# A change to a kernel

A Trainium2 kernel in raw Bass. Each change is traced through the code before it is run; then its result is given, and at the end why.

## The inputs

From the reference program:

~~~python
kernel_name = 'mk_flamingo_gated_d1_seqx_r2_1c6727'
~~~

The reference program's inputs, by name, type and shape:

~~~text
x: float32 [4, 1024, 512]
ctx_1024: float32 [4, 64, 512]
g_xattn: float32 [1]
g_ffn: float32 [1]
L0_xattn_w_q: float32 [512, 1024]
L0_xattn_w_k: float32 [512, 1024]
L0_xattn_w_v: float32 [512, 1024]
L0_xattn_w_o: float32 [1024, 512]
L0_ffn_w_gate: float32 [1536, 512]
L0_ffn_w_up: float32 [1536, 512]
L0_ffn_w_down: float32 [512, 1536]
~~~

## The kernel

This version passes the check below. Parts that the changes do not touch are left out, as marked.

~~~python
from contextlib import ExitStack
import concourse.bass as bass
from concourse import mybir
F32 = mybir.dt.float32
F32R = mybir.dt.float32r
I16 = mybir.dt.int16
U16 = mybir.dt.uint16
ALU = mybir.AluOpType
ACT = mybir.ActivationFunctionType
X = mybir.AxisListType.X
RMAX = bass.bass_isa.ReduceOp.max
P = 128
B, S, H = 4, 1024, 512
# ... lines 14 to 17 left out
TOK = B * S
KT = H // P
PAIRS = HEADS // 2
IT = I // P
QT = TOK // P
BQ = S // P
FT = TOK // 512
# ... lines 25 to 32 left out
def at(sem, base, n):
    assert n + LEAD[sem.name] >= 1, (sem.name, n)
    return sem, base + (n + LEAD[sem.name])
# ... lines 36 to 39 left out
def flamingo_block(nc, x, ctx, g_xattn, g_ffn, w_q, w_k, w_v, w_o, w_gate, w_up, w_down, out):
    xf = x.rearrange("b s d -> (b s) d")
    cf = ctx.rearrange("b s d -> (b s) d")
    of = out.rearrange("b s d -> (b s) d")
    wsc = [[nc.dram_tensor(f"w{n}_{part}", (P, IT * 512), F32).ap() for part in ("hi", "lo")]
           for n in ("gate", "up", "down")]
    x1_d = nc.dram_tensor("x1_d", (TOK, H), F32).ap()
    xn_d = nc.dram_tensor("xn_d", (TOK, H), F32).ap()
    xq_d = nc.dram_tensor("xq_d", (FT, P, KT * 512), I16).ap()
    gate_d = nc.dram_tensor("gate_d", (QT, P, IT * P), F32).ap()
    up_d = nc.dram_tensor("up_d", (QT, P, IT * P), F32).ap()
    w_src = [w_gate.rearrange("(r c p) k -> r c p k", r=ROUNDS, p=P),
             w_up.rearrange("(r c p) k -> r c p k", r=ROUNDS, p=P),
             w_down.rearrange("(r p) (c k) -> r c p k", p=P, c=3)]
    with ExitStack() as top:
        phase_sems = []
        def sb(scope, name, shape, dt):
            return scope.enter_context(nc.sbuf_tensor(name, shape, dt))
        def pb(scope, name, n=512):
            return scope.enter_context(nc.psum_tensor(name, [P, n], F32))
        def sem(name, lead=0):
            s = nc.alloc_semaphore(name=name)
            LEAD[s.name] = lead
            phase_sems.append(s)
            return s
# ... lines 65 to 68 left out
        mk = (nc, sb, pb, sem, phase_sems)
        ident = sb(top, "ident", [P, P], F32)
# ... lines 71 to 74 left out
        gmx = sb(top, "gmx", [P, 2, FT * IT], F32)
        umx = sb(top, "umx", [P, FT * IT], F32)
        fmx = sb(top, "fmx", [P, 8], F32)
        pmx = sb(top, "pmx", [P, 16], F32)
        sci = sb(top, "sci", [P, 2], I16)
        scu = sb(top, "scu", [P, 2], U16)
        (TG_X, TG_F, RAW_X, RAW_F, S_X, INV_X, S_G, INV_G, S_U, INV_U, C_F, S_F2, S_O, C_O, C_OUT,
         T0, T1, T2, T3, T4, AMAX, GPOS, GNEG, AP2, AN2) = [sc[:, n:n + 1] for n in range(25)]
        with ExitStack() as att:
            wqT = sb(att, "wqT", [P, PAIRS, H], F32)
            wo = sb(att, "wo", [P, PAIRS, H], F32)
            kT = sb(att, "kT", [P, PAIRS, B * CK], F32)
            vT = sb(att, "vT", [P, PAIRS, B * CK], F32)
            prepare(mk, cf, w_q, w_k, w_v, w_o, g_xattn, g_ffn, w_src[0], wsc[0], ident, mask, half,
                    (TG_X, TG_F, RAW_X, RAW_F), wqT, wo, kT, vT)
# ... lines 90 to 105 stand in the diff
        self.R = R
        self.w = [sb(ph, f"{tag}w{n}", [P, 512], F32) for n in range(NJ)]
        self.q = [sb(ph, f"{tag}q{n}", [P, 512], I16) for n in range(NJ)]
        self.d = [sb(ph, f"{tag}d{n}", [P, 512], F32) for n in range(NJ)]
        self.hi = [sb(ph, f"{tag}hi{n}", [P, 512], F32R) for n in range(NJ)]
        self.lo = [sb(ph, f"{tag}lo{n}", [P, 512], F32R) for n in range(NJ)]
        self.mx = sb(ph, f"{tag}mx", [P, NJ, NBLK], F32)
        self.s = sb(ph, f"{tag}s", [P, NJ, NBLK], F32)
        self.inv = sb(ph, f"{tag}inv", [P, NJ, NBLK], F32)
        self.bank = [pb(ph, f"{tag}bank{n}") for n in range(banks)]
        self.loaded = [sem(f"{tag}_loaded{n}") for n in range(NJ)]
        self.stored = [sem(f"{tag}_stored{n}", 32) for n in range(NJ)]
# ... lines 118 to 120 left out
        self.deq_done, self.turned, self.lo_done = sem(f"{tag}_deq", NJ), sem(f"{tag}_turned", NJ), sem(f"{tag}_lo", NJ)
# ... lines 122 to 125 left out
def job_load(sp, J, i, q, src):
    sp.wait_ge(*at(J.deq_done, J.R * i, q - NJ + 1))
    sp.sem_inc(J.apart, 1)
    sp.dma_start(J.w[q % NJ][:, :], src).then_inc(J.loaded[q % NJ], 16)
def job_scale(dve, J, i, q):
    n = q % NJ
    dve.wait_ge(*at(J.loaded[n], 16 * (J.R // NJ) * i, 16 * (q // NJ + 1)))
# ... lines 133 to 141 left out
def job_integer(dve, J, i, q):
# ... lines 143 to 146 left out
    dve.wait_ge(*at(J.turned, J.R * i, q - NJ + 1))
# ... lines 148 to 152 left out
    for kt in range(4):
        mm = pe.transpose(J.bank[m][:, kt * P:(kt + 1) * P], J.d[n][:, kt * P:(kt + 1) * P], ident[:, :])
    mm.then_inc(J.turned, 1)
def job_hi(act, J, i, q):
    n, m = q % NJ, q % len(J.bank)
    act.wait_ge(*at(J.stored[n], 32 * (J.R // NJ) * i, 32 * (q // NJ)))
    act.wait_ge(*at(J.turned, J.R * i, q + 1))
    act.activation(J.hi[n][:, :], J.bank[m][:, :], ACT.Copy).then_inc(J.hi_done, 1)
def job_lo(dve, J, i, q):
    n, m = q % NJ, q % len(J.bank)
    dve.wait_ge(*at(J.stored[n], 32 * (J.R // NJ) * i, 32 * (q // NJ)))
    dve.wait_ge(*at(J.hi_done, J.R * i, q + 1))
    dve.tensor_tensor(J.lo[n][:, :], J.bank[m][:, :], J.hi[n][:, :].bitcast(F32), ALU.subtract).then_inc(J.lo_done, 1)
def job_store(sp, J, i, q, dsts):
    n = q % NJ
    sp.wait_ge(*at(J.lo_done, J.R * i, q + 1))
    for part, dst in zip((J.hi[n], J.lo[n]), dsts):
        src = part[:, :].bitcast(F32)
        if len(dst.shape) == 3:
            src = src.rearrange("p (i h) -> p i h", h=P)
        sp.dma_start(dst, src).then_inc(J.stored[n], 16)
def by_input(w, r, c):
    return [d[:, bass.ds(r * (3 * 512) + c * 512, 512)] for d in w]
def prepare(mk, cf, w_q, w_k, w_v, w_o, g_xattn, g_ffn, w_src, w_dst, ident, mask, half, cols, wqT, wo, kT, vT):
    nc, sb, pb, sem, sems = mk
    TG_X, TG_F, RAW_X, RAW_F = cols
    with ExitStack() as ph:
# ... lines 180 to 184 left out
        JR = 3
        NJOBS = JR * ROUNDS
        J = Jobs(mk, ph, "pj", JR, 3)
# ... lines 188 to 190 left out
        ctx_in, wo_in, g_in = (sem(n) for n in ("ctx_in", "wo_in", "g_in"))
        wq_in, wk_in, wv_in = ([sem(f"{n}_in{r}") for r in range(2)] for n in ("wq", "wk", "wv"))
# ... lines 193 to 197 left out
        def _(sp):
# ... lines 199 to 215 left out
            for n in range(NJ):
                sp.wait_ge(*at(J.stored[n], 0, 32 * NJOBS // NJ))
            sp.wait_ge(wo_in, 16)
        @block.gpsimd
        def _(pool):
            head_starts(pool, sems)
            pool.memset(ident[:, :], 0.0).then_inc(const_set, 1)
# ... lines 223 to 234 left out
        def _(act):
            act.dma_start(RAW_X, g_xattn.unsqueeze(0).to_broadcast([P, 1])).then_inc(g_in, 16)
            act.dma_start(RAW_F, g_ffn.unsqueeze(0).to_broadcast([P, 1])).then_inc(g_in, 16)
            for kt in range(2):
                act.wait_ge(ctxT_ps, kt + 1)
                act.activation(cT[:, 2 * kt:2 * kt + 2, :].rearrange("p a b -> p (a b)"), pw[kt][:, :],
                               ACT.Copy).then_inc(ctxT_sb, 1)
            act.wait_ge(g_in, 32)
            act.activation(TG_X, RAW_X, ACT.Tanh).then_inc(tanh_done, 1)
            act.activation(TG_F, RAW_F, ACT.Tanh).then_inc(tanh_done, 1)
            with act.Fori(0, ROUNDS) as r:
                for a in range(2):
                    act.wait_ge(wqT_ps, 2 * r + a + 1)
                    act.activation(wqT[:, bass.ds(2 * r + a, 1), :].rearrange("p a b -> p (a b)"), pw[a][:, :],
                                   ACT.Copy).then_inc(wqT_sb, 1)
                job_hi(act, J, r, 0)
                act.wait_ge(k_ps, r + 1)
                act.activation(kT[:, bass.ds(2 * r, 2), :].rearrange("p a b -> p (a b)"), pk[:, :],
                               ACT.Copy).then_inc(k_sb, 1)
                job_hi(act, J, r, 1)
                act.wait_ge(v_ps, r + 1)
                act.activation(vT[:, bass.ds(2 * r, 2), :].rearrange("p a b -> p (a b)"), pv[:, :],
                               ACT.Copy).then_inc(v_sb, 1)
# ... lines 258 to 306 left out
def attend(mk, xf, x1_d, xn_d, ident, mask, half, xmx, TG_X, cols, wqT, wo, kT, vT):
    nc, sb, pb, sem, sems = mk
    S_X, INV_X, T0, T1 = cols
    with ExitStack() as ph:
# ... lines 311 to 318 left out
        xh = [sb(ph, f"xh{n}", [P, H], F32R) for n in range(2)]
        xl = [sb(ph, f"xl{n}", [P, H], F32R) for n in range(2)]
# ... lines 321 to 368 left out
        def _(sp):
            for j in range(BQ):
                sp.dma_start(xin[j][:, :], xf[j * P:(j + 1) * P, :]).then_inc(x_in[j], 16)
            def step(b, k, have):
                j = k - 3
                if have(j):
# ... lines 375 to 380 left out
                    sp.dma_start(xn_d[bass.ds(S * b + j * P, P), :], x2[n][:, :]).then_inc(x2_out[n], 16)
# ... lines 382 to 411 left out
        def _(act):
            def diagonal(b, ahead):
                for bd, t, s in ((kbd, kT, kbd_set), (vbd, vT, vbd_set)):
                    for a in range(2):
                        rows = slice(a * 64, a * 64 + 64)
                        act.activation(bd[rows, :, a * 64:a * 64 + 64], t[rows, :, bass.ds(CK * b + CK * ahead, CK)],
                                       ACT.Copy).then_inc(s, 1)
            def step(b, k, have):
# ... lines 420 to 422 left out
                if have(k - 2):
# ... lines 424 to 426 left out
                    act.activation(pTh[:, :], pT[:, :], ACT.Copy).then_inc(pTh_done, 1)
# ... lines 428 to 431 left out
                def high():
                    if have(k + 1):
                        j = k + 1
                        act.wait_ge(*tile(xT_ps, b, j))
                        act.wait_ge(*tile(s_ps, b, j - 2))
                        act.activation(xh[j % 2][:, :], pX[:, :], ACT.Copy).then_inc(xh_done, 1)
                if which != 0:
                    high()
                for n in range(8) if which is not None else ():
                    act.wait_ge(*at(ch_ps, NCH * b, NCH * ahead + 8 * which + n + 1))
                    if which == 0:
                        act.activation(Ah[:, n // 2, (n % 2) * 512:(n % 2 + 1) * 512], pT[:, (n % 2) * 512:(n % 2 + 1) * 512],
                                       ACT.Copy, scale=SCALE).then_inc(ch_hi, 1)
                    else:
                        act.activation(Vh[:, n, :], pT[:, (n % 2) * 512:(n % 2 + 1) * 512], ACT.Copy).then_inc(ch_hi, 1)
# ... lines 447 to 452 left out
        def _(dve):
            def chunk_low(b, ahead, which, n):
                dve.wait_ge(*at(ch_hi, NCH * b, NCH * ahead + 8 * which + n + 1))
                bank = pT[:, (n % 2) * 512:(n % 2 + 1) * 512]
                if which == 0:
                    cs = slice((n % 2) * 512, (n % 2 + 1) * 512)
                    dve.scalar_tensor_tensor(out=Al[:, n // 2, cs], in0=bank, scalar=SCALE, in1=Ah[:, n // 2, cs].bitcast(F32),
                                             op0=ALU.mult, op1=ALU.subtract).then_inc(ch_lo, 1)
                else:
                    dve.tensor_tensor(Vl[:, n, :], bank, Vh[:, n, :].bitcast(F32), ALU.subtract).then_inc(ch_lo, 1)
            def scores_down(b, j):
# ... lines 464 to 468 left out
                src = s3
                if j % BQ == 0:
                    dve.tensor_tensor(p3, s3, mask[:, :].unsqueeze(1).to_broadcast([P, HEADS, CK]), ALU.add).then_inc(masked, 1)
                    dve.wait_ge(masked, b + (j // BQ + 1))
                    src = p3
                dve.tensor_reduce(smx[:, n, :], src, X, ALU.max).then_inc(max_done, 1)
                dve.wait_ge(*tile(max_done, b, j))
                dve.tensor_tensor(p3, src, smx[:, n, :].unsqueeze(2).to_broadcast([P, HEADS, CK]), ALU.subtract).then_inc(sub_done, 1)
# ... lines 477 to 504 left out
            def normal(b, j):
                dve.wait_ge(*tile(rstd_done, b, j))
                dve.wait_ge(*tile(xT_ps, b, j - 2))
                dve.tensor_scalar(xn[j % 2][:, :], xin[j % BQ][:, :], mv[:, j % 2, 0:1], rs[:, j % 2, 1:2],
                                  ALU.subtract, ALU.mult).then_inc(xn_done, 1)
            def normal2(b, j):
# ... lines 511 to 514 left out
                dve.tensor_scalar(x2[n][:, :], x1[n][:, :], mv2[:, n, 0:1], rs2[:, n, 1:2],
                                  ALU.subtract, ALU.mult).then_inc(x2_done, 1)
# ... lines 517 to 519 left out
            def step(b, k, have):
# ... lines 521 to 525 left out
                if have(k - 2):
                    j = k - 2
                    dve.wait_ge(*tile(pTh_done, b, j))
                    dve.tensor_tensor(pTl[:, :], pT[:, :], pTh[:, :].bitcast(F32), ALU.subtract).then_inc(pTl_done, 1)
# ... lines 530 to 551 left out
                if have(k + 1):
                    j = k + 1
                    dve.wait_ge(*tile(xh_done, b, j))
                    dve.wait_ge(*tile(s_ps, b, j - 2))
                    dve.tensor_tensor(xl[j % 2][:, :], pX[:, :], xh[j % 2][:, :].bitcast(F32), ALU.subtract).then_inc(xl_done, 1)
# ... lines 557 to 561 left out
            dve.tensor_scalar(S_X, T1, 1.0 / QMAX, TINY, ALU.mult, ALU.max).then_inc(sx_scale, 1)
            dve.wait_ge(sx_scale, 1)
            dve.reciprocal(INV_X, S_X).then_inc(sx_scale, 1)
            dve.wait_ge(sx_scale, 2)
        @block.tensor
        def _(pe):
# ... lines 568 to 599 left out
            def scores(b, k):
                pe.wait_ge(*tile(xl_done, b, k))
# ... lines 602 to 613 left out
            def step(b, k, have):
                which, ahead = matrices(k, have)
                if have(k - 2):
# ... lines 617 to 621 left out
                    for p in range(PAIRS):
                        mm = pe.transpose(pT[:, p * P:(p + 1) * P], pr[j % 2][:, p * P:(p + 1) * P], ident[:, :])
# ... lines 624 to 626 left out
                if have(k + 1):
                    j = k + 1
                    pe.wait_ge(*tile(xn_done, b, j))
                    pe.wait_ge(*tile(xl_done, b, j - 1))
                    for kt in range(KT):
                        mm = pe.transpose(pX[:, kt * P:(kt + 1) * P], xn[j % 2][:, kt * P:(kt + 1) * P], ident[:, :])
                    mm.then_inc(xT_ps, 1)
                values(b, k, have)
# ... lines 635 to 646 stand in the diff
        xl = [sb(ph, f"gxl{n}", [P, KT, 512], F32R) for n in range(2)]
        NS = 4
        stage = [sb(ph, f"gst{n}", [P, 512], F32) for n in range(NS)]
        JR = 6
# ... lines 651 to 657 stand in the diff
        xT_ps, xq_done, xh_done, xl_done, g_ps, g_neg = (sem(f"g_{n}") for n in ("xT_ps", "xq", "xh", "xl", "ps", "neg"))
        g_sb, g_pos = sem("g_sb", 4), sem("g_pos", NS)
        red, all_, scl = sem("g_red"), sem("g_all"), sem("g_scl")
        block = ph.enter_context(nc.Block())
        JOB_AT = (0, 4, 8)
        def job_src(i, q):
            r = (i + q // JR) % ROUNDS
            q = q % JR
            if isinstance(r, int):
                return w_src[1 + q // 3][r, q % 3, :, :]
            return w_src[1 + q // 3][bass.ds(r, 1), q % 3, :, :].rearrange("a p k -> (a p) k")
        def job_dst(i, q):
            if q < 3:
                return by_input(wsc[1], i, q)
# ... lines 672 to 711 stand in the diff
                sp.wait_ge(*at(xq_out[n], 0, 16 * FT // 2))
                sp.wait_ge(*at(xr_in[n], 0, 16 * (FT // 2 + 1 + (n == 0))))
            for n in range(NJ):
                sp.wait_ge(*at(J.stored[n], 0, 32 * JR * ROUNDS // NJ))
                sp.wait_ge(*at(J.loaded[n], 0, 16 * (JR * ROUNDS // NJ + (n < 2))))
        @block.scalar
        def _(act):
            def parts(i, T):
                n = T % 2
                for kt in range(KT):
                    act.wait_ge(*at(xT_ps, 2 * KT * i, KT * T + kt + 1))
# ... lines 723 to 731 stand in the diff
                        m = IT * t + it
                        n = m % NS
                        act.wait_ge(*at(g_ps, 2 * IT * i, m + 1))
                        act.wait_ge(*at(st_out[n], 32 * IT // NS * i, 16 * (m // NS)))
                        act.wait_ge(*at(g_pos, 2 * IT * i, m - NS + 1))
# ... lines 737 to 751 stand in the diff
                        m = IT * t + it
# ... lines 753 to 760 stand in the diff
                        if it % 4 == 1:
                            job_integer(dve, J, i, q)
                        if it % 4 == 3:
                            job_lo(dve, J, i, q)
            dve.wait_ge(*at(g_pos, 0, FT * IT))
            dve.wait_ge(g_neg, FT * IT)
            dve.tensor_reduce(GPOS, gmx[:, 0, :], X, ALU.max).then_inc(red, 1)
            dve.tensor_reduce(GNEG, gmx[:, 1, :], X, ALU.min, negate=True).then_inc(red, 1)
            dve.wait_ge(all_, 2)
            dve.tensor_tensor(AMAX, AP2, AN2, ALU.max).then_inc(scl, 1)
            dve.wait_ge(scl, 1)
            dve.tensor_scalar(S_G, AMAX, 1.0 / QMAX, TINY, ALU.mult, ALU.max).then_inc(scl, 1)
            dve.wait_ge(scl, 2)
            dve.reciprocal(INV_G, S_G).then_inc(scl, 1)
            dve.wait_ge(scl, 3)
        @block.gpsimd
        def _(pool):
            head_starts(pool, sems)
            with pool.Fori(0, FT // 2) as i:
                for q in range(JR):
                    job_divide(pool, J, i, q)
            pool.wait_ge(red, 2)
            pool.partition_all_reduce(AP2, GPOS, P, RMAX).then_inc(all_, 1)
            pool.partition_all_reduce(AN2, GNEG, P, RMAX).then_inc(all_, 1)
        @block.tensor
        def _(pe):
            def transposes(i, T):
                n = T % 2
                pe.wait_ge(*at(xr_in[n], 16 * i, 16 * (T // 2 + 1)))
                for kt in range(KT):
                    if T:
                        pe.wait_ge(*at(xq_done, 2 * KT * i, KT * (T - 1) + kt + 1))
                    for q in range(4):
                        mm = pe.transpose(pX[kt][:, q * P:(q + 1) * P], xr[n][:, q, kt * P:(kt + 1) * P], ident[:, :])
                    mm.then_inc(xT_ps, 1)
# ... lines 796 to 825 stand in the diff
        NS = 3
        stage = [sb(ph, f"ust{n}", [P, 512], F32) for n in range(NS)]
        GA = 3
        GW = I // GA
        NG, NN, NM = 6, 4, 3
        gb = [sb(ph, f"gb{n}", [P, GW], F32) for n in range(NG)]
        nb = [sb(ph, f"nb{n}", [P, GW], I16) for n in range(NN)]
# ... lines 833 to 841 stand in the diff
        xh_done, xl_done, u_ps = (sem(f"u_{n}") for n in ("xh", "xl", "ps"))
        u_sb, u_max = sem("u_sb", 4), sem("u_max", NS)
        n_done, sig_done = sem("u_n"), sem("u_sig")
        m_done, f_done, kept = sem("u_m", NG), sem("u_f", NG), sem("u_kept", NG)
        link_s, red, all_, pos_n, pos_sig, pos_m, fmx_set, apart_p, apart_v = (sem(f"u_{n}") for n in
            ("link", "red", "all", "pos_n", "pos_sig", "pos_m", "fmx_set", "apart_p", "apart_v"))
        block = ph.enter_context(nc.Block())
        sig_at = {it: [gr for gr in range(GR) if gr * (IT - 1) // GR == it] for it in range(IT)}
        end_at = {it: sig_at.get(it - 1, []) for it in range(IT)}
# ... lines 851 to 856 stand in the diff
            sp.dma_start(gb[gr % NG][:, :], src)\
              .then_inc(g_in[gr % NG], 16)
# ... lines 859 to 885 stand in the diff
            for n in range(NG):
                sp.wait_ge(g_in[n], 16 * (GROUPS // NG + 1))
        @block.gpsimd
        def _(pool):
            head_starts(pool, sems)
            def integer(i, t, gr):
                n = gr % NG
                pool.wait_ge(*at(kept, 2 * GR * i, GR * t + gr - NN + 1))
                pool.wait_ge(*at(g_in[n], 32 * GR // NG * i, 16 * GR // NG * t + 16 * (gr // NG) + 16))
                pool.sem_inc(apart_p, 1)
                pool.tensor_scalar(nb[gr % NN][:, :], gb[n][:, :], INV_G, 0.0, ALU.mult, ALU.add).then_inc(n_done, 1)
            def sigmoid_int(h, i, t, gr):
                g0 = GR * t + gr + GROUPS * h
# ... lines 899 to 901 left out
                pool.tensor_scalar(mb[gr % NM][:, :], gb[gr % NG][:, :], SIG_ONE, 0.0, ALU.mult, ALU.add).then_inc(m_done, 1)
            for h in range(2):
                with pool.Fori(0, HT // 2) as i:
                    for t in range(2):
                        for gr in range(GR):
                            if h == 0:
                                integer(i, t, gr)
                            if gr >= 1:
                                sigmoid_int(h, i, t, gr - 1)
# ... lines 911 to 914 left out
            pool.wait_ge(red, 2)
            pool.partition_all_reduce(T1, T0, P, RMAX).then_inc(all_, 1)
        @block.scalar
        def _(act):
# ... lines 919 to 925 stand in the diff
                        act.wait_ge(g_in[n], 16 * (GROUPS // NG + 1))
                with act.Fori(0, HT // 2) as i:
                    for t in range(2):
                        T = t + HT * h
                        for it in range(IT):
                            n = it % NS
                            m = IT * T + it
                            act.wait_ge(*at(u_ps, 2 * IT * i, m + 1))
                            act.wait_ge(*at(st_out[n], 32 * IT // NS * i, 16 * (m // NS)))
                            act.wait_ge(*at(u_max, 2 * IT * i, m - NS + 1))
                            act.activation(stage[n][:, :], pU[it % 4][:, :], ACT.Copy, scale=S_X).then_inc(u_sb, 1)
                            for gr in sig_at[it]:
                                g0 = GR * t + gr + GROUPS * h
                                if h == 0:
                                    act.wait_ge(*at(n_done, 2 * GR * i, g0 + 1))
                                    src = nb[gr % NN][:, :]
                                else:
# ... lines 943 to 951 stand in the diff
            def link(ins):
                seq[0] += 1
                ins.then_inc(link_s, 1)
                dve.wait_ge(link_s, seq[0])
# ... lines 956 to 963 stand in the diff
                with dve.Fori(0, HT // 2) as i:
                    for t in range(2):
                        T = t + HT * h
                        for it in range(IT):
                            m = IT * T + it
                            dve.wait_ge(*at(u_sb, 2 * IT * i, m + 1))
                            dve.tensor_reduce(umx[:, bass.ds(2 * IT * i + m, 1)], stage[it % NS][:, :], X, ALU.max,
                                              apply_absolute_value=True).then_inc(u_max, 1)
                            for gr in end_at[it]:
                                g0 = GR * t + gr + GROUPS * h
                                dve.wait_ge(*at(m_done, 2 * GR * i, g0 + 1))
                                if h == 0:
                                    dve.wait_ge(*at(kept, 2 * GR * i, g0 - 1))
                                    dve.sem_inc(apart_v, 1)
                                    dve.tensor_tensor_reduce(out=gb[gr % NG][:, :], in0=nb[gr % NN][:, :], in1=mb[gr % NM][:, :],
                                                             scale=-1.0, scalar=fmx[:, gr % NG:gr % NG + 1], op0=ALU.mult, op1=ALU.max,
                                                             accum_out=fmx[:, gr % NG:gr % NG + 1]).then_inc(f_done, 1)
                                    dve.tensor_copy(group(i, t, gr), nb[gr % NN][:, :]).then_inc(kept, 1)
# ... lines 982 to 990 stand in the diff
                    dve.tensor_reduce(T0, fmx[:, 0:NG], X, ALU.max).then_inc(red, 1)
                    dve.wait_ge(all_, 1)
                    dve.wait_ge(pos_m, 1)
                    link(dve.tensor_copy(T2, sci[:, 0:1]))
                    link(dve.tensor_copy(T3, scu[:, 0:1]))
                    link(dve.tensor_tensor(T4, T2, T3, ALU.mult))
                    link(dve.tensor_tensor(T2, T4, T1, ALU.max))
                    link(dve.tensor_scalar(T3, S_G, 1.0 / SIG_ONE, None, ALU.mult))
# ... lines 999 to 1002 left out
            dve.wait_ge(*at(u_max, 0, FT * IT))
            dve.tensor_reduce(T0, umx[:, :], X, ALU.max).then_inc(red, 1)
            dve.wait_ge(all_, 2)
            link(dve.tensor_scalar(S_U, T1, 1.0 / QMAX, TINY, ALU.mult, ALU.max))
            link(dve.reciprocal(INV_U, S_U))
        @block.tensor
        def _(pe):
            for h in range(2):
# ... lines 1011 to 1030 stand in the diff
            NB = 4
            BY_ABS = 3
            ub = [sb(ph, f"xub{n}", [P, I], F32) for n in range(NB)]
            ui = [sb(ph, f"xui{n}", [P, I], I16) for n in range(NB)]
            ga = [sb(ph, f"xga{n}", [P, I], I16) for n in range(BY_ABS)]
# ... lines 1036 to 1043 left out
            def _(sp):
                with sp.Fori(0, QT // NB) as i:
                    for n in range(NB):
                        if n < BY_ABS:
                            sp.wait_ge(*at(ui_done, BY_ABS * i, n - BY_ABS + 1))
# ... lines 1049 to 1056 stand in the diff
                    for n in range(NB):
                        if n < BY_ABS:
                            act.wait_ge(*at(p_done, NB * i, n - NB + 1))
                            act.wait_ge(*at(u_in[n], 16 * i, 16))
                            act.activation(ui[n][:, :], ub[n][:, :], ACT.Abs, scale=INV_U).then_inc(ui_done, 1)
                            act.activation(ga[n][:, :], row_tile(NB * i + n), ACT.Abs).then_inc(ga_done, 1)
            @block.vector
            def _(dve):
# ... lines 1065 to 1069 left out
                dve.memset(pmx[:, :], 0.0).then_inc(pmx_set, 1)
                dve.wait_ge(pmx_set, 1)
                with dve.Fori(0, QT // NB) as i:
                    for n in range(NB):
                        dve.wait_ge(*at(p_done, NB * i, n))
                        if n < BY_ABS:
                            dve.wait_ge(*at(ga_done, BY_ABS * i, n + 1))
                            dve.sem_inc(apart, 1)
                            dve.tensor_tensor_reduce(out=pp[:, :], in0=ga[n][:, :], in1=ui[n][:, :], scale=1.0,
                                                     scalar=pmx[:, n:n + 1], op0=ALU.mult, op1=ALU.max,
                                                     accum_out=pmx[:, n:n + 1]).then_inc(p_done, 1)
# ... lines 1081 to 1087 left out
                dve.tensor_reduce(T0, pmx[:, :], X, ALU.max).then_inc(red, 1)
# ... lines 1089 to 1106 left out
        with ExitStack() as ph:
# ... lines 1108 to 1112 left out
            xr = [sb(ph, f"dxr{n}", [P, H], F32) for n in range(2)]
# ... lines 1114 to 1118 left out
            ui_done, o_done, oh_done, ol_done, d_ps, y_done = (sem(f"d_{n}", 4) for n in ("ui", "o", "oh", "ol", "ps", "y"))
            d_sems = [*y_out, ui_done, o_done, oh_done, ol_done, d_ps, y_done]
            block = ph.enter_context(nc.Block())
            NU = 4
            def load_up(sp, i, g):
                src = up_d[bass.ds(NU * i + g, 1), :, :].rearrange("a p k -> (a p) k")
                sp.wait_ge(*at(ui_done, NU * i, g - 1))
                sp.dma_start(ub[g % 2][:, :], src).then_inc(u_in[g % 2], 16)
            def load_x(sp, i, g):
                src = x1_d[bass.ds(NU * P * i + g * P, P), :]
                sp.wait_ge(*at(y_done, NU * i, g - 1))
                sp.dma_start(xr[g % 2][:, :], src).then_inc(x_in[g % 2], 16)
# ... lines 1131 to 1157 left out
            def _(act):
                with act.Fori(0, QT // NU) as i:
                    for g in range(NU):
# ... lines 1161 to 1163 left out
                        act.activation(ui[n][:, :], ub[n][:, :], ACT.Copy, scale=INV_U).then_inc(ui_done, 1)
                        act.wait_ge(*at(o_done, NU * i, g + 1))
                        act.wait_ge(*at(d_ps, NU * i, g - 1))
                        act.activation(oh[n][:, :], oq[n][:, :], ACT.Copy).then_inc(oh_done, 1)
            @block.vector
            def _(dve):
# ... lines 1170 to 1182 left out
                def low(i, g):
                    n = g % 2
                    dve.wait_ge(*at(oh_done, NU * i, g + 1))
                    dve.tensor_tensor(ol[n][:, :], oq[n][:, :], oh[n][:, :].bitcast(F32), ALU.subtract).then_inc(ol_done, 1)
                for g in range(2):
                    quantize(0, g)
                    low(0, g)
                with dve.Fori(0, QT // NU - 1) as i:
                    for g in range(NU):
                        quantize(i, g + 2)
                        finish(i, g)
                        low(i, g + 2)
                for g in range(NU):
                    if g < 2:
                        quantize(QT // NU - 1, g + 2)
                    finish(QT // NU - 1, g)
                    if g < 2:
# ... lines 1200 to 1206 stand in the diff
                        pe.wait_ge(*at(ol_done, NU * i, g + 1))
                        pe.wait_ge(*at(y_done, NU * i, g - 3))
                        for it in range(IT):
                            cs = slice(it * P, (it + 1) * P)
                            for os_, Ws in ((oh[n], Wh), (oh[n], Wl), (ol[n], Wh)):
                                mm = pe.matmul(pD[g % 4][:, :], os_[:, cs], Ws[:, it, :],
                                               start=(it == 0 and os_ is oh[n] and Ws is Wh),
# ... lines 1214 to 1232 left out
~~~

## The check

Each version is built for the chip and then run in the instruction-level simulator with its race detector on. The run must end, and the outputs must be finite and agree with the reference within bounds. A version can fail by a data race, a semaphore race, a deadlock, NaN or inf, wrong values, a read of memory that it has not written, or a refusal by the build. The simulator fills memory that was never written with NaN and refuses most reads of bytes that still belong to an earlier tile.

## Change 1, to the kernel above

~~~diff
--- before.py
+++ after.py
@@ -90,16 +90,23 @@
             release_sems()
             attend(mk, xf, x1_d, xn_d, ident, mask, half, xmx, TG_X, (S_X, INV_X, T0, T1), wqT, wo, kT, vT)
             release_sems()
-        gate_phase(mk, xn_d, xq_d, gate_d, wsc, w_src, ident, gmx, S_X, INV_X,
-                   (GPOS, GNEG, AP2, AN2, AMAX, S_G, INV_G))
         with ExitStack() as ff:
+            W = [sb(ff, f"W{part}", [P, IT, 512], F32R) for part in ("h", "l")]
+            w_in = [[sem(f"w_{n}_in{c}") for c in range(4)] for n in ("gate", "up", "down")]
+            load_w = [lambda eng, c, d=d, s=s: load_weights(eng, W, d, s, c) for d, s in zip(wsc, w_in)]
+            gate_phase(mk, xn_d, xq_d, gate_d, wsc, w_src, W, w_in[0], load_w, ident, gmx, S_X, INV_X,
+                       (GPOS, GNEG, AP2, AN2, AMAX, S_G, INV_G))
             nq = sb(ff, "nq", [P, QT, I], I16)
-            up_phase(mk, xq_d, gate_d, up_d, wsc[1], nq, umx, fmx, sci, scu, S_X,
+            up_phase(mk, xq_d, gate_d, up_d, W, w_in[1], load_w[2], nq, umx, fmx, sci, scu, S_X,
                      (S_G, INV_G, AP2, S_F2, C_F, S_U, INV_U), (T0, T1, T2, T3, T4))
-            down_phase(mk, up_d, x1_d, of, wsc[2], nq, pmx,
+            down_phase(mk, up_d, x1_d, of, W, w_in[2], nq, pmx,
                        (S_F2, S_U, INV_U, S_O, C_O, C_OUT, TG_F), (T0, T1, T2, T3))
 NJ = 3
 ROUNDS = 4
+def load_weights(eng, W, d, w_in, c):
+    for part, src in zip(W, d):
+        eng.dma_start(part[:, 3 * c:3 * c + 3, :].bitcast(F32),
+                      src.rearrange("p (i k) -> p i k", k=512)[:, 3 * c:3 * c + 3, :]).then_inc(w_in[c], 16)
 class Jobs:
     def __init__(self, mk, ph, tag, R, banks):
         nc, sb, pb, sem, _ = mk
@@ -635,12 +642,11 @@
                 if which == 0:
                     scores(b, k)
             schedule(pe, step)
-def gate_phase(mk, xn_d, xq_d, gate_d, wsc, w_src, ident, gmx, S_X, INV_X, cols):
+def gate_phase(mk, xn_d, xq_d, gate_d, wsc, w_src, W, w_in, load_w, ident, gmx, S_X, INV_X, cols):
     nc, sb, pb, sem, sems = mk
     GPOS, GNEG, AP2, AN2, AMAX, S_G, INV_G = cols
     with ExitStack() as ph:
-        Wh = sb(ph, "gWh", [P, IT, 512], F32R)
-        Wl = sb(ph, "gWl", [P, IT, 512], F32R)
+        Wh, Wl = W
         xr = [sb(ph, f"xr{n}", [P, 4, H], F32) for n in range(2)]
         xq = [sb(ph, f"gxq{n}", [P, KT, 512], I16) for n in range(2)]
         xh = [sb(ph, f"gxh{n}", [P, KT, 512], F32R) for n in range(2)]
@@ -651,7 +657,6 @@
         J = Jobs(mk, ph, "gj", JR, 1)
         pX = [pb(ph, f"gpX{n}") for n in range(4)]
         pG = [pb(ph, f"gpG{n}") for n in range(3)]
-        w_in = [sem(f"g_w_in{n}") for n in range(4)]
         xr_in = [sem(f"g_xr_in{n}") for n in range(2)]
         xq_out = [sem(f"g_xq_out{n}", 16) for n in range(2)]
         st_out = [sem(f"g_st_out{n}", 16) for n in range(NS)]
@@ -672,40 +677,41 @@
             return [d.rearrange("p (i h) -> p i h", h=H)[:, 4 * (q - 3):4 * (q - 3) + 4, bass.ds(i * P, P)] for d in wsc[2]]
         def rows(T):
             return xn_d[bass.ds(T * 512, 512), :].rearrange("(q p) d -> p q d", p=P)
+        def traffic(sp, i, last=False):
+            for t in range(2):
+                sp.wait_ge(*at(xq_done, 2 * KT * i, KT * t + KT))
+                sp.dma_start(xq_d[bass.ds(2 * i + t, 1), :, :].rearrange("a p k -> (a p) k"),
+                             xq[t][:, :, :].rearrange("p k n -> p (k n)")).then_inc(xq_out[t], 16)
+                for it in range(IT):
+                    m = IT * t + it
+                    n = m % NS
+                    sp.wait_ge(*at(g_sb, 2 * IT * i, m + 1))
+                    sp.dma_start(gate_d[bass.ds(8 * i + 4 * t, 4), :, it * P:(it + 1) * P].rearrange("q p n -> p q n"),
+                                 stage[n][:, :].rearrange("p (q n) -> p q n", q=4)).then_inc(st_out[n], 16)
+                    if it == 6:
+                        src = rows((2 * i + (t + 3)) % FT)
+                        sp.wait_ge(*at(xT_ps, 2 * KT * i, KT * t + 2 * KT))
+                        sp.dma_start(xr[(t + 1) % 2][:, :, :], src).then_inc(xr_in[(t + 1) % 2], 16)
+                    if it in (2, 6, 10):
+                        q = 3 * t + it // 4
+                        job_load(sp, J, i, q + 2, job_src(i, q + 2))
+                    if it in (5, 9, 11):
+                        q = 3 * t + (5, 9, 11).index(it)
+                        job_store(sp, J, i, q, job_dst(i, q))
         @block.sync
         def _(sp):
             sp.dma_start(xr[0][:, :, :], rows(0)).then_inc(xr_in[0], 16)
             for c in range(4):
-                for W, d in ((Wh, wsc[0][0]), (Wl, wsc[0][1])):
-                    sp.dma_start(W[:, 3 * c:3 * c + 3, :].bitcast(F32),
-                                 d.rearrange("p (i k) -> p i k", k=512)[:, 3 * c:3 * c + 3, :]).then_inc(w_in[c], 16)
-                if c == 0:
+                load_w[0](sp, c)
+                if c == 2:
                     sp.dma_start(xr[1][:, :, :], rows(1)).then_inc(xr_in[1], 16)
             for q in range(2):
                 job_load(sp, J, 0, q, job_src(0, q))
             sp.wait_ge(*at(xT_ps, 0, KT))
             sp.dma_start(xr[0][:, :, :], rows(2)).then_inc(xr_in[0], 16)
-            with sp.Fori(0, FT // 2) as i:
-                for t in range(2):
-                    sp.wait_ge(*at(xq_done, 2 * KT * i, KT * t + KT))
-                    sp.dma_start(xq_d[bass.ds(2 * i + t, 1), :, :].rearrange("a p k -> (a p) k"),
-                                 xq[t][:, :, :].rearrange("p k n -> p (k n)")).then_inc(xq_out[t], 16)
-                    for it in range(IT):
-                        m = IT * t + it
-                        n = m % NS
-                        sp.wait_ge(*at(g_sb, 2 * IT * i, m + 1))
-                        sp.dma_start(gate_d[bass.ds(8 * i + 4 * t, 4), :, it * P:(it + 1) * P].rearrange("q p n -> p q n"),
-                                     stage[n][:, :].rearrange("p (q n) -> p q n", q=4)).then_inc(st_out[n], 16)
-                        if it == 6:
-                            src = rows((2 * i + (t + 3)) % FT)
-                            sp.wait_ge(*at(xT_ps, 2 * KT * i, KT * t + 2 * KT))
-                            sp.dma_start(xr[(t + 1) % 2][:, :, :], src).then_inc(xr_in[(t + 1) % 2], 16)
-                        if it in (2, 6, 10):
-                            q = 3 * t + it // 4
-                            job_load(sp, J, i, q + 2, job_src(i, q + 2))
-                        if it in (5, 9, 11):
-                            q = 3 * t + (5, 9, 11).index(it)
-                            job_store(sp, J, i, q, job_dst(i, q))
+            with sp.Fori(0, FT // 2 - 1) as i:
+                traffic(sp, i)
+            traffic(sp, FT // 2 - 1, last=True)
             for n in range(NS):
                 sp.wait_ge(*at(st_out[n], 0, 16 * FT * IT // NS))
             for n in range(2):
@@ -723,9 +729,12 @@
                     if kt == 0:
                         act.wait_ge(*at(xq_out[n], 16 * i, 16 * (T // 2)))
                     act.activation(xq[n][:, kt, :], pX[kt][:, :], ACT.Copy, scale=INV_X).then_inc(xq_done, 1)
-                act.wait_ge(*at(xq_done, 2 * KT * i, KT * T + KT))
-                act.activation(xh[n][:, :, :], xq[n][:, :, :], ACT.Copy).then_inc(xh_done, 1)
+            def high(i, T, kt):
+                act.wait_ge(*at(xq_done, 2 * KT * i, KT * T + kt + 1))
+                act.activation(xh[T % 2][:, kt, :], xq[T % 2][:, kt, :], ACT.Copy).then_inc(xh_done, 1)
             parts(0, 0)
+            for kt in range(KT):
+                high(0, 0, kt)
             with act.Fori(0, FT // 2) as i:
                 for t in range(2):
                     for it in range(IT):
@@ -737,15 +746,18 @@
                         act.activation(stage[n][:, :], pG[m % 3][:, :], ACT.Copy, scale=S_X).then_inc(g_sb, 1)
                         if it == 4:
                             parts(i, t + 1)
+                        if it in range(5, 5 + KT):
+                            high(i, t + 1, it - 5)
                         if it in (3, 7, 11):
                             job_hi(act, J, i, 3 * t + it // 4)
         @block.vector
         def _(dve):
-            def low(i, T):
+            def low(i, T, kt):
                 n = T % 2
-                dve.wait_ge(*at(xh_done, 2 * i, T + 1))
-                dve.tensor_tensor(xl[n][:, :, :], xq[n][:, :, :], xh[n][:, :, :].bitcast(F32), ALU.subtract).then_inc(xl_done, 1)
-            low(0, 0)
+                dve.wait_ge(*at(xh_done, 2 * KT * i, KT * T + kt + 1))
+                dve.tensor_tensor(xl[n][:, kt, :], xq[n][:, kt, :], xh[n][:, kt, :].bitcast(F32), ALU.subtract).then_inc(xl_done, 1)
+            for kt in range(KT):
+                low(0, 0, kt)
             with dve.Fori(0, FT // 2) as i:
                 for t in range(2):
                     for it in range(IT):
@@ -753,8 +765,8 @@
                         dve.wait_ge(*at(g_sb, 2 * IT * i, m + 1))
                         dve.tensor_reduce(gmx[:, 1, bass.ds(2 * IT * i + m, 1)], stage[m % NS][:, :], X, ALU.min).then_inc(g_neg, 1)
                         dve.tensor_reduce(gmx[:, 0, bass.ds(2 * IT * i + m, 1)], stage[m % NS][:, :], X, ALU.max).then_inc(g_pos, 1)
-                        if it == 6:
-                            low(i, t + 1)
+                        if it in range(6, 6 + KT):
+                            low(i, t + 1, it - 6)
                         q = 3 * t + it // 4
                         if it % 4 == 0:
                             job_scale(dve, J, i, q)
@@ -796,30 +808,34 @@
             transposes(0, 0)
             with pe.Fori(0, FT // 2) as i:
                 for t in range(2):
-                    pe.wait_ge(*at(xl_done, 2 * i, t + 1))
                     for it in range(IT):
                         m = IT * t + it
                         if it % 3 == 0:
                             pe.wait_ge(w_in[it // 3], 32)
                         pe.wait_ge(*at(g_sb, 2 * IT * i, m - 2))
-                        product(pe, pG[m % 3], Wh, Wl, xh[t], xl[t], it).then_inc(g_ps, 1)
+                        if it == 0:
+                            ready = lambda kt: pe.wait_ge(*at(xl_done, 2 * KT * i, KT * t + kt + 1))
+                        else:
+                            ready = None
+                        product(pe, pG[m % 3], Wh, Wl, xh[t], xl[t], it, ready).then_inc(g_ps, 1)
                         if it == 3:
                             transposes(i, t + 1)
                         if it % 4 == 3:
                             job_turn(pe, J, i, 3 * t + it // 4, ident)
-def product(pe, ps, Wh, Wl, xh, xl, it):
+def product(pe, ps, Wh, Wl, xh, xl, it, ready):
     for kt in range(KT):
+        if ready:
+            ready(kt)
         for Ws, xs in ((Wh, xh), (Wh, xl), (Wl, xh)):
             mm = pe.matmul(ps[:, :], Ws[:, it, kt * P:(kt + 1) * P], xs[:, kt, :],
                            start=(kt == 0 and Ws is Wh and xs is xh), stop=(kt == KT - 1 and Ws is Wl))
     return mm
-def up_phase(mk, xq_d, gate_d, up_d, w_d, nq, umx, fmx, sci, scu, S_X, cols, tmp):
+def up_phase(mk, xq_d, gate_d, up_d, W, w_in, load_next, nq, umx, fmx, sci, scu, S_X, cols, tmp):
     nc, sb, pb, sem, sems = mk
     S_G, INV_G, GMAX, S_F2, C_F, S_U, INV_U = cols
     T0, T1, T2, T3, T4 = tmp
     with ExitStack() as ph:
-        Wh = sb(ph, "uWh", [P, IT, 512], F32R)
-        Wl = sb(ph, "uWl", [P, IT, 512], F32R)
+        Wh, Wl = W
         xq = sb(ph, "uxq", [P, KT, 512], I16)
         xh = [sb(ph, f"uxh{n}", [P, KT, 512], F32R) for n in range(2)]
         xl = [sb(ph, f"uxl{n}", [P, KT, 512], F32R) for n in range(2)]
@@ -833,9 +849,9 @@
         mb = [sb(ph, f"mb{n}", [P, GW], U16) for n in range(NM)]
         pU = [pb(ph, f"pU{n}") for n in range(4)]
         HT = FT // 2
+        SPLIT_AT = (1, 3, 5, 7)
         GROUPS = QT * I // GW
         GR = GROUPS // HT
-        w_in = [sem(f"u_w_in{n}") for n in range(4)]
         xq_in = sem("u_xq_in")
         g_in = [sem(f"u_g_in{n}") for n in range(NG)]
         st_out = [sem(f"u_st_out{n}", 16) for n in range(NS)]
@@ -851,6 +867,21 @@
         gate_g = gate_d.rearrange("q p (a k) -> q p a k", a=GA)
         def group(i, t, gr):
             return nq[:, bass.ds(2 * GR // GA * i + (GR // GA * t + gr // GA), 1), (gr % GA) * GW:(gr % GA + 1) * GW].rearrange("p a k -> p (a k)")
+        def traffic(sp, h, i, last=False):
+            for t in range(2):
+                T = t + HT * h
+                src = xq_d[bass.ds((2 * i + (T + 1)) % FT, 1), :, :].rearrange("a p k -> (a p) k")
+                sp.wait_ge(*at(xl_done, 2 * KT * i, KT * (T + 1)))
+                sp.dma_start(xq[:, :, :].rearrange("p k n -> p (k n)"), src).then_inc(xq_in, 16)
+                for it in range(IT):
+                    n = it % NS
+                    sp.wait_ge(*at(u_sb, 2 * IT * i, IT * T + it + 1))
+                    sp.dma_start(up_d[bass.ds(8 * i + 4 * T, 4), :, it * P:(it + 1) * P].rearrange("q p n -> p q n"),
+                                 stage[n][:, :].rearrange("p (q n) -> p q n", q=4)).then_inc(st_out[n], 16)
+                    for gr in end_at[it] if h == 0 else ():
+                        refill(sp, i, t, gr)
+                    if last and t == 1 and it % 3 == 2:
+                        load_next(sp, it // 3)
         def refill(sp, i, t, gr):
             src = gate_g[bass.ds((2 * GR // GA * i + (GR // GA * t + (gr + NG) // GA)) % QT, 1), :, gr % GA, :].rearrange("a p k -> (a p) k")
             sp.wait_ge(*at(f_done, 2 * GR * i, GR * t + gr + 1))
@@ -859,27 +890,13 @@
         @block.sync
         def _(sp):
             sp.dma_start(xq[:, :, :].rearrange("p k n -> p (k n)"), xq_d[0, :, :]).then_inc(xq_in, 16)
-            for c in range(4):
-                for W, d in ((Wh, w_d[0]), (Wl, w_d[1])):
-                    sp.dma_start(W[:, 3 * c:3 * c + 3, :].bitcast(F32),
-                                 d.rearrange("p (i k) -> p i k", k=512)[:, 3 * c:3 * c + 3, :]).then_inc(w_in[c], 16)
-                if c == 0:
-                    for n in range(NG):
-                        sp.dma_start(gb[n][:, :], gate_g[n // GA, :, n % GA, :]).then_inc(g_in[n], 16)
-            for h in range(2):
-                with sp.Fori(0, HT // 2) as i:
-                    for t in range(2):
-                        T = t + HT * h
-                        src = xq_d[bass.ds((2 * i + (T + 1)) % FT, 1), :, :].rearrange("a p k -> (a p) k")
-                        sp.wait_ge(*at(xl_done, 2 * i, T + 1))
-                        sp.dma_start(xq[:, :, :].rearrange("p k n -> p (k n)"), src).then_inc(xq_in, 16)
-                        for it in range(IT):
-                            n = it % NS
-                            sp.wait_ge(*at(u_sb, 2 * IT * i, IT * T + it + 1))
-                            sp.dma_start(up_d[bass.ds(8 * i + 4 * T, 4), :, it * P:(it + 1) * P].rearrange("q p n -> p q n"),
-                                         stage[n][:, :].rearrange("p (q n) -> p q n", q=4)).then_inc(st_out[n], 16)
-                            for gr in end_at[it] if h == 0 else ():
-                                refill(sp, i, t, gr)
+            for n in range(NG):
+                sp.dma_start(gb[n][:, :], gate_g[n // GA, :, n % GA, :]).then_inc(g_in[n], 16)
+            with sp.Fori(0, HT // 2) as i:
+                traffic(sp, 0, i)
+            with sp.Fori(0, HT // 2 - 1) as i:
+                traffic(sp, 1, i)
+            traffic(sp, 1, HT // 2 - 1, last=True)
             for n in range(NS):
                 sp.wait_ge(*at(st_out[n], 0, 16 * FT * IT // NS))
             sp.wait_ge(xq_in, 16 * (FT + 1))
@@ -919,7 +936,8 @@
             act.wait_ge(pos_n, 1)
             act.activation(T3, sci[:, 0:1], ACT.Sigmoid, scale=S_G).then_inc(pos_sig, 1)
             act.wait_ge(xq_in, 16)
-            act.activation(xh[0][:, :, :], xq[:, :, :], ACT.Copy).then_inc(xh_done, 1)
+            for kt in range(KT):
+                act.activation(xh[0][:, kt, :], xq[:, kt, :], ACT.Copy).then_inc(xh_done, 1)
             for h in range(2):
                 if h == 1:
                     for n in range(NG):
@@ -943,9 +961,10 @@
                                     act.wait_ge(*at(m_done, 2 * GR * i, g0 - NG + 1))
                                     src = group(i, t, gr)
                                 act.activation(gb[gr % NG][:, :], src, ACT.Sigmoid, scale=S_G).then_inc(sig_done, 1)
-                            if it == 3:
+                            if it in SPLIT_AT:
+                                kt = SPLIT_AT.index(it)
                                 act.wait_ge(*at(xq_in, 32 * i, 16 * T + 32))
-                                act.activation(xh[(t + 1) % 2][:, :, :], xq[:, :, :], ACT.Copy).then_inc(xh_done, 1)
+                                act.activation(xh[(t + 1) % 2][:, kt, :], xq[:, kt, :], ACT.Copy).then_inc(xh_done, 1)
         @block.vector
         def _(dve):
             seq = [0]
@@ -956,8 +975,9 @@
             dve.memset(fmx[:, 0:NG], 0.0).then_inc(fmx_set, 1)
             dve.wait_ge(fmx_set, 1)
             dve.tensor_scalar(sci[:, 0:1], GMAX, INV_G, None, ALU.mult).then_inc(pos_n, 1)
-            dve.wait_ge(xh_done, 1)
-            dve.tensor_tensor(xl[0][:, :, :], xq[:, :, :], xh[0][:, :, :].bitcast(F32), ALU.subtract).then_inc(xl_done, 1)
+            for kt in range(KT):
+                dve.wait_ge(xh_done, kt + 1)
+                dve.tensor_tensor(xl[0][:, kt, :], xq[:, kt, :], xh[0][:, kt, :].bitcast(F32), ALU.subtract).then_inc(xl_done, 1)
             dve.wait_ge(pos_sig, 1)
             dve.tensor_scalar(scu[:, 0:1], T3, SIG_ONE, None, ALU.mult).then_inc(pos_m, 1)
             for h in range(2):
@@ -982,9 +1002,10 @@
                                 else:
                                     dve.scalar_tensor_tensor(out=group(i, t, gr), in0=group(i, t, gr), scalar=C_F, in1=mb[gr % NM][:, :],
                                                              op0=ALU.mult, op1=ALU.mult).then_inc(f_done, 1)
-                            if it == 4:
-                                dve.wait_ge(*at(xh_done, 2 * i, T + 2))
-                                dve.tensor_tensor(xl[(t + 1) % 2][:, :, :], xq[:, :, :], xh[(t + 1) % 2][:, :, :].bitcast(F32),
+                            if it - 1 in SPLIT_AT:
+                                kt = SPLIT_AT.index(it - 1)
+                                dve.wait_ge(*at(xh_done, 2 * KT * i, KT * (T + 1) + kt + 1))
+                                dve.tensor_tensor(xl[(t + 1) % 2][:, kt, :], xq[:, kt, :], xh[(t + 1) % 2][:, kt, :].bitcast(F32),
                                                   ALU.subtract).then_inc(xl_done, 1)
                 if h == 0:
                     dve.wait_ge(*at(f_done, 0, GROUPS))
@@ -1011,20 +1032,21 @@
                 with pe.Fori(0, HT // 2) as i:
                     for t in range(2):
                         T = t + HT * h
-                        pe.wait_ge(*at(xl_done, 2 * i, T + 1))
                         for it in range(IT):
                             if it % 3 == 0:
                                 pe.wait_ge(w_in[it // 3], 32)
                             pe.wait_ge(*at(u_sb, 2 * IT * i, IT * T + it - 3))
-                            product(pe, pU[it % 4], Wh, Wl, xh[t], xl[t], it).then_inc(u_ps, 1)
-def down_phase(mk, up_d, x1_d, of, w_d, nq, pmx, cols, tmp):
+                            if it == 0:
+                                ready = lambda kt: pe.wait_ge(*at(xl_done, 2 * KT * i, KT * T + kt + 1))
+                            else:
+                                ready = None
+                            product(pe, pU[it % 4], Wh, Wl, xh[t], xl[t], it, ready).then_inc(u_ps, 1)
+def down_phase(mk, up_d, x1_d, of, W, w_in, nq, pmx, cols, tmp):
     nc, sb, pb, sem, sems = mk
     S_F2, S_U, INV_U, S_O, C_O, C_OUT, TG_F = cols
     T0, T1, T2, T3 = tmp
     with ExitStack() as dn:
-        Wh = sb(dn, "dWh", [P, IT, H], F32R)
-        Wl = sb(dn, "dWl", [P, IT, H], F32R)
-        w_in = sem("d_w_in")
+        Wh, Wl = W
         def row_tile(g):
             return nq[:, bass.ds(g, 1), :].rearrange("p a k -> p (a k)")
         with ExitStack() as ph:
@@ -1049,8 +1071,6 @@
                         else:
                             sp.wait_ge(*at(us_done, i, 0))
                         sp.dma_start(ub[n][:, :], up_d[bass.ds(NB * i + n, 1), :, :].rearrange("a p k -> (a p) k")).then_inc(u_in[n], 16)
-                for W, d in ((Wh, w_d[0]), (Wl, w_d[1])):
-                    sp.dma_start(W[:, :, :].bitcast(F32), d.rearrange("p (i k) -> p i k", k=H)).then_inc(w_in, 16)
             @block.scalar
             def _(act):
                 with act.Fori(0, QT // NB) as i:
@@ -1200,7 +1220,8 @@
                         low(QT // NU - 1, g + 2)
             @block.tensor
             def _(pe):
-                pe.wait_ge(w_in, 32)
+                for c in range(4):
+                    pe.wait_ge(w_in[c], 32)
                 with pe.Fori(0, QT // NU) as i:
                     for g in range(NU):
                         n = g % 2
~~~

### Trace

1. The hunks in diff order.
 - Top level: `W` (two tiles `[P, IT, 512]` F32R), `w_in` (three lists of four semaphores) and `load_w` (three closures over `load_weights`) move to the `ff` scope. The phase signatures change.
 - `load_weights`: two DMAs per chunk into `W[...][:, 3c:3c+3, :]`, each adding 16 to `w_in[c]`.
 - Gate head: `Wh, Wl = W`; the local `w_in` goes.
 - Gate sync: the body becomes `traffic(sp, i, last=False)`; the loop has one trip fewer plus a peeled last trip; chunks load through `load_w[0]`; the `xr[1]` load moves to `c == 2`.
 - Gate scalar, vector and tensor: `xh`/`xl` are made per `kt`, with `xh_done`/`xl_done` counted in units of `KT`; `product` gains `ready`.
 - Up head: W is shared, the local `w_in` goes and `SPLIT_AT` is added.
 - Up sync: `traffic(sp, h, i, last)` with `load_next`; the old weight-load loop is removed.
 - Up scalar, vector, tensor: the same per-`kt` split.
 - Down: shared W, its load loop removed, four waits on `w_in[c]`.

2. Sizes: `IT` is 12 (chunks `3c:3c+3`, c to 3), `KT` 4, `FT` 8, `HT` 4. W is 2 x 12 x 512 x 4 = 49152 bytes per partition, the same as each phase's own pair before. `nq` is entered after `gate_phase` returns, so the gate phase does not hold it. The stack order is W, then `nq`, then the phase tiles. No phase grows. Closed.

3. Gate peeling. The register loop covers i = 0, 1, 2 and the last call uses i = 3. `job_src(3, 7)` gives r = (3 + 1) % 4 = 0, an int, so the int branch returns. `rows((6 + 4) % 8)` is rows(2), in bounds. `at(sem, 2 * IT * 3, m + 1)` is plain arithmetic. Stores run to m = 23 in each trip, so counts are those of four trips. The end waits, such as `16 * FT * IT // NS`, still match. Closed.

4. Is gate's `xh[(t+1) % 2]` overwritten under a running matmul? At it = 5 the scalar engine has passed `act.wait_ge(*at(g_ps, 2 * IT * i, m + 1))` with m = 12t + 5. That covers every product of the previous tile, which used this slot, because the Trainium skill's TensorE page says MATMULs complete in program order. `xl` is written by vector at it = 6..9 after `g_sb` m + 1, which follows the same wait. Closed.

5. Can `xq[n]` be overwritten while `low` still reads it? `parts(i, t+1)` runs at it = 4 of tile t, into the slot of tile t - 1. The scalar engine has by then seen `g_ps` for tile t, whose it = 0 product waited on all four `xl_done` counts of tile t, later than those of t - 1. The store out of `xq` is covered by the wait on `xq_out` at kt = 0. Closed.

6. Gate counts. `high(i, T, kt)` waits for `xq_done` at KT*T + kt + 1; `low` waits for `xh_done` at the same form; PE waits for `xl_done` at `KT * t + kt + 1` over base 2*KT*i. Prologue: four `high` and four `low`, giving counts 4, and t = 0, i = 0 asks for 1..4. At i = 3, t = 1 PE asks for 24 + 4 + 4 = 32; increments are 4 + 28 by then. The `ready` lambda is called inside `product` at once, so its captured `t` is current. Closed.

7. Gate weights: `load_w[0](sp, c)` adds 16 twice to `w_in[0][c]`; PE waits `w_in[it // 3], 32`. The list handed in is `w_in[0]`. These sources were written by `prepare`, whose sync drains `J.stored`. Closed.

8. Up split counts. Scalar writes `xh[(t+1) % 2]` at it = 1, 3, 5, 7 after `u_ps` m + 1, so the slot's earlier readers are done. Vector follows at it = 2, 4, 6, 8 with `KT * (T + 1) + kt + 1`. Sync reloads `xq` only after `xl_done` reaches KT*(T + 1), and each of those subtractions follows the scalar read of the same `kt`. At T = 0 the four prologue subtractions supply 4. Closed.

9. Who loads the up weights? Tracing W and `w_in[1]`:
 - Top level passes `W, w_in[1], load_w[2]` to `up_phase`. So inside it, `w_in` is the "up" list and `load_next` loads the down weights into `w_in[2]`.
 - The removed block in up sync was the loop issuing both parts with `.then_inc(w_in[c], 16)`. Its replacement keeps only the `xq` and `gb` loads.
 - `load_next(sp, it // 3)` increments `w_in[2]`, not `w_in[1]`.
 - The only place left for `load_w[1]` is the gate phase, which receives the whole list. Gate `traffic` takes `last` but its body never tests it: it has the `xq_d` store, the `gate_d` store, the `xr` load, `job_load` and `job_store`, nothing more. Gate sync then goes straight to the drain waits on `st_out`, `xq_out`, `xr_in`, `J.stored` and `J.loaded`.
 - Could a left-out line call it? Left-out lines are untouched by the change, while `load_w` and `load_weights` are new names, so such a line cannot. Gate's scalar, vector, gpsimd and tensor blocks also contain no such call.

10. Consequence. In up, PE at h = 0, i = 0, t = 0, it = 0 executes `pe.wait_ge(w_in[0], 32)` on the first semaphore of the "up" list. Its increments over the whole kernel total 0, and its lead is 0 by default `sem(name, lead=0)`. Could a head start raise it? The printed `at` adds `LEAD`, which is 0 here, and this wait does not use `at`; `head_starts` is left out, but a lead of 0 gives it nothing to add. So PE waits for ever, `u_ps` stays at 0, scalar stops at `act.wait_ge(*at(u_ps, ..., m + 1))`, and sync stops at `u_sb`. Every schedule meets this.

11. Could something fail earlier? Down chunk loads: chunk c at it = 3c + 2 follows `u_sb` for that `it`, hence its product, so W is free there; it is not reached anyway. The moved `xr[1]` load still precedes its reader's wait on `xr_in[1]`, with the same total. `load_weights` keeps the old access patterns and the old F32 bitcast, so nothing new for the build. W in the gate phase is read only after its loads. No earlier fault appears.

12. Weighing: the split copies, the peeled trips and the down prefetch all close. The missing load of the up weights does not: the semaphores that PE waits on have no incrementer. Stale gate weights would give wrong values only if PE got past the wait, which it cannot. The forecast is a hang at the first product of the up phase.

Verdict before the run: it deadlocks (chance of passing: 3 in 100).

### Result

The version deadlocked.

~~~text
DeadlockException: Deadlock detected!
simulate(): machine quiescent with 5 timeline(s) still parked — deadlock:
  The program has branches, so an instruction said to be still to come may never run.
  Core 0: PE is stuck at I-11878 (FusedRegOps, just before kernel.py:830): w_up_in0 (Sem104) is 0 and must be >= 32. Nothing found on this core adds to it under that name.
  Core 0: DVE is stuck at I-11729 (FusedRegOps, just before kernel.py:990): u_sb (Sem160) is 4 and must be >= 5. ACT I-7073 (Activation, kernel.py:954) would add 1, but comes 2 instructions after I-11673, where ACT is stuck; 47 more instructions would add to it.
  Core 0: SP is stuck at I-11595 (FusedRegOps, just before kernel.py:879): u_sb (Sem160) is 4 and must be >= 5. ACT I-7073 (Activation, kernel.py:954) would add 1, but comes 2 instructions after I-11673, where ACT is stuck; 47 more instructions would add to it.
  Core 0: PL is stuck at I-6255 (EventSemaphore, just before kernel.py:919): u_sig (Sem163) is 0 and must be >= 1. ACT I-7079 (Activation, kernel.py:963) would add 1, but comes 4 instructions after I-11673, where ACT is stuck; 95 more instructions would add to it.
  Core 0: ACT is stuck at I-11673 (FusedRegOps, just before kernel.py:954): u_ps (Sem159) is 0 and must be >= 1. PE I-9903 (Matmult, kernel.py:830) would add 1, but comes 16 instructions after I-11878, where PE is stuck; 47 more instructions would add to it.
~~~

## Trying a fix

Steps 9 and 10 found this: PE waits for `w_up_in0` to reach 32, but it stays 0, and nothing adds to it. Gate `traffic` ignores `last`, so `load_w[1]` is never called. Its last trip must load freed chunks, after that trip's `J.stored` counts confirm the `wsc[1]` writes.

~~~diff
--- before.py
+++ after.py
@@ -699,4 +699,9 @@
                         q = 3 * t + (5, 9, 11).index(it)
                         job_store(sp, J, i, q, job_dst(i, q))
+                    if last and t == 1 and it % 3 == 2:
+                        if it == 2:
+                            for s in range(NJ):
+                                sp.wait_ge(*at(J.stored[s], 32 * (JR // NJ) * i, 32))
+                        load_w[1](sp, it // 3)
         @block.sync
         def _(sp):
~~~

Each chunk is loaded after `g_sb` for its last product, so W is free. Both parts bring every up semaphore to 32. At i = 3, t = 1, it = 2 the three waits require 192 + 32 plus lead 32, covering the up stores; later stores are issued after these waits. No space is added. Loads may cross the block end, as the down prefetch does. The chief risk is a fault in the up or down phase that the hang hid. Chance of passing: 86 in 100.

The patched version passed the check.

The patched version passed the check and was not run on a chip. The patch cures the fault and keeps the prefetch. Its wait is wider than chunk 0 needs: chunk 0 of `wsc[1]` holds only round 0's stores, yet its load waits for round 3's. The cause's "Its last trip must load freed chunks" is too strong, since loading at the start of up sync would also supply the count. No run tested the `J.stored` wait alone.

## Why change 1 failed

The deciding rule comes from the message and the code: a wait for a count above the semaphore's value never ends when nothing adds to that semaphore. Before the change, up sync loaded both parts itself, raised its own `w_in`, and ran after the gate phase had drained `J.stored`. A chip would hang too; the Trainium skill's hang page lists unsatisfiable semaphore waits as a cause (not run).

The trace in hindsight. The forecast was right. Step 9 decided it, and the message confirmed the stuck waits that step 10 predicted. Step 10 leaned on the left-out `head_starts` giving a lead of 0 nothing to add; the printed value 0 settles that doubt. The first run exercised the per-`kt` split in the up phase only in the prologue, since it stopped at the first up product. The patched version passes with those lines unchanged.

To carry over. When loads that raise a semaphore move out of the phase that waits on it, list for each semaphore list its waits and its actual calls, and check that a new flag such as `last` is really tested. Check also that the earlier phase has finished storing what the moved load reads.
